# A change to a kernel

A Trainium2 kernel in raw Bass. Each change is traced through the code before it is run; then its result is given, and at the end why.

## The inputs

From the reference program:

~~~python
kernel_name = 'mk_adj_ffn_d2_adj_r2_5ee16c'
~~~

The reference program's inputs, by name, type and shape:

~~~text
x: float32 [1536, 128]
adj: int32 [1536, 1536]
L0_gnn_W: float32 [128, 128]
L0_gnn_bW: float32 [128]
L0_gnn_a1: float32 [16]
L0_gnn_a2: float32 [16]
L0_gnn_ab: float32 []
L0_ffn_gate_w: float32 [128, 16]
L0_ffn_gate_b: float32 [16]
L0_ffn_w1: float32 [16, 128, 256]
L0_ffn_w2: float32 [16, 128, 256]
L0_ffn_w3: float32 [16, 256, 128]
L1_gnn_W: float32 [128, 128]
L1_gnn_a_src: float32 [128, 1]
L1_gnn_a_dst: float32 [128, 1]
L1_ffn_route_id: int32 [64]
L1_ffn_Wi: float32 [256, 128]
L1_ffn_bi: float32 [256]
L1_ffn_Wr: float32 [2, 16, 256, 256]
L1_ffn_br: float32 [2, 16, 256]
L1_ffn_Ws: float32 [2, 1, 256, 256]
L1_ffn_bs: float32 [2, 1, 256]
L1_ffn_Wo: float32 [128, 256]
L1_ffn_bo: float32 [128]
~~~

## The kernel

This version passes the check below. Parts that the changes do not touch are left out, as marked.

~~~python
from contextlib import ExitStack
import concourse.bass as bass
from concourse import mybir
F32 = mybir.dt.float32
BF16 = mybir.dt.bfloat16
I32 = mybir.dt.int32
U32 = mybir.dt.uint32
ALU = mybir.AluOpType
ACT = mybir.ActivationFunctionType
AX = mybir.AxisListType.X
P = 128
N = 1536
T = N // P
C = 128
H = 8
D = C // H
D1 = D + 1
E = 16
HID = 256
KC = HID // P
PARTS = 3
SLOT_TILES = 40
GROUPS = 64
GT = N // GROUPS
# ... lines 25 to 27 left out
BIG = 2.0 ** 100
EPS = 1e-5
SLOPE = 0.2
K_ID, K_TRI, K_HM, K_IOTA, K_SLOT, K_FT = 0, 128, 256, 264, 280, 320
K_END = K_FT + FT
HS = 104
X_B, X_D, X_ONE = 0, PARTS * D1, 2 * PARTS * D1
R2 = 2 * D1
V1 = C + 1
VS = PARTS * V1 + 1
ST = 5
RING = 4
CW = 3 * P
LN_TILES = 3
LN_PARTS = T // LN_TILES
def layernorm(nc, signals, mem, n, variance, sync=None, pool_start=None, pool_end=None, dve_start=None,
              gap=None, dve_end=None, act_start=None, act_end=None, pe_start=None, product=None, pe_end=None,
              loaded=None, ident_in=None):
    xr, xn, xT, ident, st, mv, rstd, half, psum = mem
    scale, normed, turned, taken_a, taken_d, stats, var = signals
# ... lines 48 to 53 left out
    with nc.Block() as block:
        if sync is not None:
            @block.sync
            def _(sp):
                sync(sp)
        @block.vector
        def _(dve):
            if dve_start is not None:
                dve_start(dve)
            if loaded is not None:
                for q in range(3):
                    dve.wait_ge(loaded[q], 16)
# ... lines 66 to 72 left out
            for t in range(T):
                if t % LN_TILES == 0:
                    dve.wait_ge(scale, scales * n + (1 + 2 * (t // LN_TILES + 1)))
                nc.vector.tensor_scalar(xn[:, t, :], xr[:, t, :], mv[:, t, 0:1], rstd[:, t:t + 1],
                                        ALU.subtract, ALU.mult).then_inc(normed, 1)
# ... lines 78 to 82 left out
        def _(pool):
            if pool_start is not None:
                pool_start(pool)
            nc.gpsimd.memset(half[:], -0.5).then_inc(scale, 1)
            for p in range(LN_PARTS):
                part = slice(LN_TILES * p, LN_TILES * p + LN_TILES)
                variance(pool, p)
                nc.gpsimd.tensor_scalar(rstd[:, part], mv[:, part, 1], EPS, None, ALU.add).then_inc(scale, 1)
                pool.wait_ge(scale, scales * n + (2 + 2 * p))
                nc.gpsimd.tensor_tensor(rstd[:, part], rstd[:, part], half[:, part], ALU.pow).then_inc(scale, 1)
            if pool_end is not None:
                pool_end(pool)
        @block.tensor
        def _(pe):
            if pe_start is not None:
                pe_start(pe)
            if ident_in is not None:
                pe.wait_ge(ident_in, 16)
            for t in range(T):
                pe.wait_ge(normed, T * n + t + 1)
                last = nc.tensor.transpose(psum[:, t // 4, P * (t % 4):P * (t % 4) + P], xn[:, t, :], ident)
                if t % 4 == 3:
                    last.then_inc(turned, 1)
            if product is not None:
                for q in range(3):
                    third_taken(pe, q)
                    product(pe, q)
            if pe_end is not None:
                pe_end(pe)
        @block.scalar
        def _(act):
            if act_start is not None:
                act_start(act)
            for q in range(0, T // 4, 2):
                act.wait_ge(turned, 3 * n + q + 1)
                nc.scalar.activation(xT[:, 512 * q:512 * q + 512], psum[:, q, :], ACT.Copy).then_inc(taken_a, 1)
            if act_end is not None:
                act_end(act)
def build(nc, x, adjT, gW, gb, ga1, ga2, gab, gate_w, gate_b, w1, w2, w3, uW, uas, uad,
          route, WiT, bi, WrT, WsT, WoT, bo, consts, out):
    with ExitStack() as ctx:
# ... lines 124 to 141 left out
        def bump(kb, end):
            at = [kb * 1024]
# ... lines 144 to 152 left out
        psum = ctx.enter_context(nc.psum_tensor("psum", [P, 8, 512], F32))
        cst = sb("cst", [P, K_END], F32)
        xr = sb("xr", [P, T, C], F32)
        xn = sb("xn", [P, T, C], F32)
        xT = sb("xT", [P, N], F32)
        mT = sb("mT", [P, N], F32)
        hrow = sb("hrow", [P, T, C], F32)
# ... lines 160 to 164 left out
        onesf = sb("onesf", [P, P], F32)
        trib = sb("trib", [P, P], BF16)
        ident = cst[:, K_ID:K_ID + P]
        def keep_busy(pe, n, bank):
            with pe.Fori(0, n // 8) as _:
                for k in range(8):
                    nc.tensor.matmul(psum[:, bank, 0:P], onesb[:], onesb[:], start=True, stop=True,
                                     skip_group_check=True)
        ln_signals = [sem(f"ln_{x}") for x in (
            "scale", "normed", "turned", "taken_a", "taken_d", "stats", "var")]
        ln_mem = (xr, xn, xT, ident, st, mv, rstd, half, psum)
        s_bcast = nc.dram_tensor("si_rows", (H, N), F32, kind="Internal").ap()
        slots_in = nc.dram_tensor("slots_in", (SLOT_TILES * P, C), F32, kind="Internal").ap()
        slots_out = nc.dram_tensor("slots_out", (SLOT_TILES * P, C), F32, kind="Internal").ap()
        uW_sb = sb("uW_sb", [P, C], F32)
# ... lines 180 to 185 left out
        zeroed, zero_set = sem("zeroed"), sem("zero_set")
        zero = sb("zero", [P, C], F32)
        x_in, consts_in, weights_in = [sem(f"x_in{q}") for q in range(3)], sem("consts_in"), sem("weights_in")
        adj_in = [sem(f"adj_in{k}") for k in range(ST)]
        M = region(0, (T, N), BF16)
        MB = region(36, (T, N), BF16)
        siB = region(72, (2, N), F32)
        S = [region(84 + 3 * k, (N,), BF16) for k in range(4)]
        for whole in (mT[:, :], hrow[:, :, :].rearrange("p t c -> p (t c)"), xT[:, :]):
# ... lines 195 to 197 left out
        stage = region(84, (ST, N), I32)
        X = region(117, (T, H, HS), BF16)
        vr = ((region(136.5, (T * H, D1), F32), region(143, (T * H, D1), F32)),
              (region(152, (T * H, D1), F32), region(162.5, (T * H, D1), F32)))
        S34 = region(149.5, (T * H, R2), F32)
        YD = region(162.5, (T * H, D1), F32)
        early = bump(149.5, 152)
        gW_sb = early([P, C], F32)
        cols = sb("cols", [P, 8], F32)
        a16 = sb("a16", [P, 2 * H], F32)
        sc = sb("sc", [P, T, 2 * H], F32)
        gB = sb("gB", [P, 2 * H], F32)
        gcol = sb("gcol", [2 * H, 1], F32)
        gdiag = sb("gdiag", [2 * H, 2 * H], F32)
        srow = region(162.5, (N,), F32)
        sjg = early([P, T, H], F32)
        nsj = sb("nsj", [P, T, H], F32)
        tA = early([P, T, H], F32)
        tC = early([P, T, H], F32)
        fB = sb("fB", [P, T * H], F32)
        fD = early([P, T * H], F32)
        fA = sb("fA", [P, T * H], F32)
        fC = sb("fC", [P, T * H], F32)
        deg = sb("deg", [P, T], F32)
        emp = sb("emp", [P, T], F32)
        hsum = sb("hsum", [P, C], F32)
        si_in = [sem("si_in0"), sem("si_in1")]
        mb_made, dch = sem("mb_made"), sem("p1_dch")
        m_dve, m_act, m_pool = sem("m_dve"), sem("m_act"), sem("m_pool")
        def load_adjacency(sp, a, b):
            for t in range(a, b):
                if t >= ST:
                    sp.wait_ge(mb_made, t - ST + 1)
                sp.dma_start(stage[:, t % ST, :], adjT[P * t:P * t + P, :]).then_inc(adj_in[t % ST], 16)
        LATE = 8
        def masks(dve, a, b):
            for t in range(a, b):
                dve.wait_ge(adj_in[t % ST], 16 * (t // ST + 1))
                nc.vector.tensor_scalar(MB[:, t, :], stage[:, t % ST, :], 0.0, BIG, ALU.is_equal,
                                        ALU.mult).then_inc(mb_made, 1)
        ones_made = sem("ones_made")
        def load_first(sp):
            for q in range(3):
                sp.dma_start(xr[:, 4 * q:4 * q + 4, :],
                             x.rearrange("(t p) c -> p t c", p=P)[:, 4 * q:4 * q + 4, :]).then_inc(x_in[q], 16)
            sp.dma_start(cst[:], consts).then_inc(consts_in, 16)
            load_adjacency(sp, 0, 2)
            for dst, src in ((gW_sb[:], gW), (cols[:, 0:1], gb), (cols[:, 1:2], ga1), (cols[:, 2:3], ga2),
                             (cols[:, 3:4], gab.partition_broadcast(P))):
                sp.dma_start(dst, src).then_inc(weights_in, 16)
            load_adjacency(sp, 2, ST + 4)
# ... lines 249 to 254 stand in the diff
            if q == 0:
                pe.wait_ge(weights_in, 80)
# ... lines 257 to 402 stand in the diff
            "s_ready", "u_ready", "u_free", "acc_full", "acc_free", "y_full", "y_free"))
        Sv = S34.rearrange("p (t h) c -> p t h c", h=H)
        YDv = YD.rearrange("p (t h) c -> p t h c", h=H)
        x1_ready = sem("at_x1_ready")
        alike = region(143, (T, C), F32)
        U0 = 2 * T
        PAIRS = H // 2 - 1
        YT = (0, 5)
# ... lines 411 to 421 stand in the diff
                pool.wait_ge(y_free, T + 1)
                nc.gpsimd.tensor_scalar(emp[:], deg[:], 0.0, 1.0 / N, ALU.is_equal, ALU.mult)\
                    .then_inc(x1_ready, 1)
                pool.wait_ge(x1_ready, 2)
                nc.gpsimd.tensor_tensor(alike, hsum[:].unsqueeze(1).to_broadcast([P, T, C]),
                                        emp[:].unsqueeze(2).to_broadcast([P, T, C]), ALU.mult)\
                    .then_inc(x1_ready, 1)
                pool.wait_ge(x1_ready, 3)
                nc.gpsimd.tensor_tensor(xn[:], xn[:], alike, ALU.add).then_inc(x1_ready, 1)
# ... lines 431 to 437 stand in the diff
                        back = ACT_TILES[k - SR] + 1 if k >= SR else ACT_TILES[k - SR + NA] + 1 - T
                        act.wait_ge(u_ready, T * h + (U0 + back))
                        nc.scalar.activation(S[k % SR], siB[:, hh, :], ACT.Identity,
                                             bias=sc[:, t, bass.ds(h + H, 1)]).then_inc(s_ready, 1)
                head(0, 0, 0)
                with act.Fori(0, PAIRS) as i:
                    head(2 * i + 1, 1, i)
                    head(2 * i + 2, 0, i + 1)
                head(H - 1, 1, H // 2 - 1)
            @block.vector
            def _(dve):
                dve.sem_inc(u_ready, U0)
                dve.sem_inc(acc_free, 2)
                dve.sem_inc(y_free, 1)
                def take_y(m):
                    dve.wait_ge(y_full, m + 1)
                    yb = psum[:, 6, 0:H * 52].rearrange("p (h c) -> p h c", h=H)
                    nc.vector.tensor_reduce(
                        YDv[:, bass.ds(m, 1), :, :].squeeze(1),
                        yb[:, :, 0:PARTS * D1].rearrange("p h (k c) -> p h c k", k=PARTS), AX,
                        ALU.add)
                    nc.vector.tensor_copy(deg[:, bass.ds(m, 1)], yb[:, 0, 51:52]).then_inc(y_free, 1)
                def take_head(h, hh):
                    dve.wait_ge(acc_full, h + 1)
                    for b in range(3):
                        out_ = Sv[:, 4 * b:4 * b + 4, bass.ds(h, 1), :].squeeze(2)\
                            .rearrange("p t (f c) -> p t f c", f=2)
                        acc = psum[:, 3 * hh + b, :].rearrange("p (t c) -> p t c", t=4)
                        for f, at in enumerate((X_B, X_D)):
                            last = nc.vector.tensor_reduce(
                                out_[:, :, f, :], acc[:, :, at:at + PARTS * D1]
                                .rearrange("p t (k c) -> p t c k", k=PARTS), AX, ALU.add)
                    last.then_inc(acc_free, 1)
                def head(h, hh, trip, before, ys):
                    dve.wait_ge(si_in[hh], 16 * trip + 16)
                    for t in range(T):
                        if before is None and t >= LATE:
                            nc.vector.tensor_scalar(M[:, t, :], MB[:, t, :], 0.0, None, ALU.is_equal)\
                                .then_inc(m_dve, 1)
                        dve.wait_ge(u_free, T * h + (t + 1))
                        if t in ACT_TILES:
                            k = ACT_TILES.index(t)
                            dve.wait_ge(s_ready, NA * h + (k + 1))
                            nc.vector.tensor_tensor(U[:, t % 4, :], S[k % SR], MB[:, t, :],
                                                    ALU.is_gt).then_inc(u_ready, 1)
                        else:
                            nc.vector.scalar_tensor_tensor(
                                U[:, t % 4, :], siB[:, hh, :], nsj[:, t, bass.ds(h, 1)], M[:, t, :],
# ... lines 486 to 488 left out
                        if before is not None and t == 4:
                            take_head(before, 1 - hh)
# ... lines 491 to 497 left out
            def _(pe):
                pe.sem_inc(u_free, 4)
                def masked(m):
                    pe.wait_ge(y_free, m + 1)
                    for j in range(T):
                        y = nc.tensor.matmul(psum[:, 6, 0:H * 52], M[:, j, bass.ds(m * P, P)],
                                             X[:, j, :, X_D:X_D + 52], start=(j == 0), stop=(j == T - 1))
                    y.then_inc(y_full, 1)
                def head(h, hh, ys):
                    pe.wait_ge(acc_free, h + 1)
                    for t in range(T):
                        pe.wait_ge(u_ready, T * h + (U0 + t + 1))
                        for b in range(T):
                            last = nc.tensor.matmul(
                                psum[:, 3 * hh + b // 4, P * (b % 4):P * (b % 4) + 2 * PARTS * D1],
                                U[:, t % 4, P * b:P * b + P],
                                X[:, t, bass.ds(h, 1), 0:2 * PARTS * D1].squeeze(1),
                                start=(t == 0 and b % 4 == 0), stop=(t == T - 1), skip_group_check=True)
# ... lines 516 to 542 left out
        G, SMALL, STEPS, SKEW = T * H // 3, 8, 11, 3
# ... lines 544 to 550 left out
        with nc.Block() as block:
            @block.vector
            def _(dve):
# ... lines 554 to 570 left out
                def step(q, s_):
                    g, ts = slice(G * q, G * q + G), range(4 * q, 4 * q + 4)
# ... lines 573 to 605 left out
            def _(sp):
                for dst, src in ((gates_w[:], gate_w), (gates_b[:], gate_b.squeeze(0).partition_broadcast(P)),
                                 (route_i[:], route)):
                    sp.dma_start(dst, src).then_inc(gw_in, 16)
                for k, w in enumerate((w1, w2, w3)):
                    sp.dma_start(Wexp[:, :, HID * k:HID * k + HID], w).then_inc(w_in, 16)
                load_adjacency2(sp, 0, 6)
                sp.wait_ge(c2, done[Q - 1, 1])
                load_adjacency2(sp, 6, S2)
            @block.gpsimd
            def _(pool):
                for q in range(Q):
                    third = slice(4 * q, 4 * q + 4)
                    pool.wait_ge(c2, done[q, 9])
                    nc.gpsimd.tensor_scalar(rstd[:, third], mv[:, third, 1], EPS, None, ALU.add).then_inc(scale2, 1)
                    pool.wait_ge(scale2, 2 * q + 1)
                    nc.gpsimd.tensor_tensor(rstd[:, third], rstd[:, third], half[:, third], ALU.pow)\
                        .then_inc(scale2, 1)
            @block.tensor
            def _(pe):
# ... lines 626 to 642 left out
            def _(act):
                for q in range(Q):
                    act.wait_ge(c2, done[q, 5])
                    nc.scalar.activation(e1[:, G * q:G * q + G], tmp[:, G * q:G * q + G], ACT.Exp)\
                        .then_inc(elu_e, 1)
                for q in range(Q):
                    act.wait_ge(turned2, q + 1)
                    nc.scalar.activation(xT[:, 512 * q:512 * q + 512], psum[:, q, :], ACT.Copy).then_inc(taken2, 1)
# ... lines 651 to 685 left out
        with nc.Block() as block:
            @block.sync
            def _(sp):
                load_adjacency2(sp, S2, T)
            @block.tensor
            def _(pe):
# ... lines 692 to 712 left out
            def _(act):
                act.wait_ge(d_e2, 1)
                nc.scalar.activation(e2[:], e2[:], ACT.Exp).then_inc(e2_ready, 1)
                nc.scalar.preload_act_table(ACT.Silu)
            @block.vector
            def _(dve):
# ... lines 719 to 742 left out
                nc.vector.tensor_tensor(e2[:], mx[:, :, 1], mx[:, :, 0], ALU.subtract).then_inc(d_e2, 1)
# ... lines 744 to 781 left out
                nc.vector.tensor_reduce(gpos[:], grk[:], AX, ALU.add).then_inc(g_col, 1)
# ... lines 783 to 793 left out
            def _(pool):
                pool.wait_ge(pos_ready, 1)
                for t in range(T):
                    for k in range(2):
                        nc.gpsimd.indirect_dma_start(
                            slots_in, bass.IndirectOffsetOnAxis(ap=pos[:, k, t:t + 1].bitcast(U32), axis=0),
                            xn[:, t, :], None).then_inc(scattered[t // (T - 3)], 16)
                pool.wait_ge(scattered[0], 16 * (2 * T - 6))
                pool.wait_ge(scattered[1], 16 * 6)
# ... lines 803 to 813 left out
        with nc.Block() as block:
            @block.sync
            def _(sp):
                for k in range(RING):
                    sp.dma_start(xs[:, k, :], slots_v[:, k, :]).then_inc(xs_in[k], 16)
                with sp.Fori(0, SLOT_TILES // RING - 1) as i:
                    for k in range(RING):
                        sp.wait_ge(turned, RING * i + k + 1)
                        sp.dma_start(xs[:, k, :], slots_v[:, bass.ds(RING * i + (RING + k), 1), :].squeeze(1))\
                            .then_inc(xs_in[k], 16)
            @block.tensor
            def _(pe):
# ... lines 826 to 828 left out
                def turn(n, k, trip):
                    pe.wait_ge(xs_in[k], 16 * trip + 16)
                    pe.wait_ge(xt_ready, n + 1)
                    nc.tensor.transpose(psum[:, k % 2, 0:P], xs[:, k, :], ident).then_inc(turned, 1)
# ... lines 833 to 863 left out
            def _(act):
# ... lines 865 to 867 left out
                def turn(n, k):
                    act.wait_ge(turned, n + 1)
                    act.wait_ge(multiplied, n + 1)
                    nc.scalar.activation(xsT[:, k % 2, :], psum[:, k % 2, 0:P], ACT.Copy).then_inc(xt_ready, 1)
# ... lines 872 to 876 left out
                def outputs(n, k):
                    act.wait_ge(y_made, n + (RING + 1))
                    nc.scalar.activation(yall[:, bass.ds(n, 1), :].squeeze(1), psum[:, 4 + k % 2, 0:C],
                                         ACT.Copy).then_inc(y_ready, 1)
# ... lines 881 to 898 left out
                act.wait_ge(y_out, 16 * SLOT_TILES // RING)
            @block.vector
            def _(dve):
# ... lines 902 to 958 left out
        def scores(act, c, first=0, end=T):
            if c >= 2:
                act.wait_ge(z_used, c + 1)
            for t in range(first, end):
                nc.scalar.activation(U1[:, 1 - c % 2, t, :], fsB[:, CW * c:CW * c + CW], ACT.Identity,
                                     bias=fdc[:, t:t + 1]).then_inc(z_t, 1)
# ... lines 965 to 976 left out
        q_w, q_hTs, q_fs, q_fd, q_fc, q_hr, q_hsum, q_c, q_fac, q_hrs, q_fss, q_t, q_v, q_sa, q_sd, q_ones, \
            q_fcs, q_hs = (sem(f"p6_{n}") for n in ("w", "hTs", "fs", "fd", "fc", "hr", "hsum", "c", "fac",
# ... lines 979 to 984 left out
        def spread(pool):
            pool.wait_ge(u_in, 48)
            nc.gpsimd.tensor_scalar(uas_rep, onesf[:], ua_sb[:, 0:1], None, ALU.mult).then_inc(q_w, 1)
            nc.gpsimd.tensor_scalar(uad_rep, onesf[:], ua_sb[:, 1:2], None, ALU.mult).then_inc(q_w, 1)
# ... lines 989 to 992 left out
        def projected(act):
            for q in range(3):
                act.wait_ge(q_hT, q + 1)
                nc.scalar.activation(mT[:, 512 * q:512 * q + 512], psum[:, 3 + q, :], ACT.Copy).then_inc(q_hTs, 1)
        layernorm(nc, ln_signals, ln_mem, 1, lambda pool, p: pool.wait_ge(var3, LN_TILES * (p + 1)),
                  sync=preload_attention2, pool_start=gather, dve_start=combine,
                  act_start=lambda act: nc.scalar.preload_act_table(ACT.Exp),
                  product=project2, pool_end=spread, act_end=projected)
        with nc.Block() as block:
            @block.sync
            def _(sp):
                sp.dma_start(Wall, WrT).then_inc(wall_in, 16)
            @block.tensor
            def _(pe):
# ... lines 1007 to 1033 left out
            def _(act):
                for q in range(3):
                    act.wait_ge(q_hr, q + 1)
                    nc.scalar.activation(hrow[:, 4 * q:4 * q + 4, :].rearrange("p t c -> p (t c)"),
                                         psum[:, (6, 7, 4)[q], :], ACT.Copy).then_inc(q_hrs, 1)
                act.wait_ge(q_t, 1)
                nc.scalar.activation(f1[:, 3, :], fdg, ACT.Exp, scale=SLOPE).then_inc(q_fac, 1)
                nc.scalar.activation(f1[:, 1, :], fdg, ACT.Exp).then_inc(q_fac, 1)
                act.wait_ge(q_t, 3)
                nc.scalar.activation(f1[:, 0, :], tAC[:, 0, :], ACT.Exp).then_inc(q_fac, 1)
                nc.scalar.activation(f1[:, 2, :], tAC[:, 1, :], ACT.Exp).then_inc(q_fac, 1)
                for k, at in enumerate((VS, 0)):
                    act.wait_ge(q_v, 2 * (k + 1))
                    nc.scalar.activation(X1[:, :, at:at + V1], vr1[k][0], ACT.Copy).then_inc(q_sa, 1)
                for k, at in enumerate((VS, 0)):
                    act.wait_ge(q_sd, k + 1)
                    nc.scalar.activation(X1[:, :, at + V1:at + 2 * V1], vr1[k][1], ACT.Copy).then_inc(q_sa, 1)
                for q in range(3):
                    act.wait_ge(q_fs, q + 1)
                    nc.scalar.activation(fsB[:, 512 * q:512 * q + 512], psum[:, (5, 0, 1)[q], :],
                                         ACT.Copy).then_inc(q_fss, 1)
# ... lines 1055 to 1058 left out
                nc.scalar.activation(hsum[:], psum[:, 2, 0:C], ACT.Copy).then_inc(q_hs, 1)
            @block.vector
            def _(dve):
                for q in range(3):
                    dve.wait_ge(q_fd, q + 1)
                    nc.vector.tensor_reduce(gmax[:, q:q + 1], psum[:, q, :], AX, ALU.max).then_inc(q_c, 1)
                dve.wait_ge(q_c, 3)
                nc.vector.tensor_reduce(gmax[:, 3:4], gmax[:, 0:3], AX, ALU.max).then_inc(q_c, 1)
# ... lines 1067 to 1069 left out
                nc.vector.tensor_scalar(fdg, fc[:, :, 1], gmax[:, 3:4], None, ALU.subtract).then_inc(q_t, 1)
# ... lines 1071 to 1078 left out
                halves = tuple(zip(vr1, (f1[:, 3, :], f1[:, 1, :]), (VS, 0)))
                for k, ((v1, r1), f, at) in enumerate(halves):
# ... lines 1081 to 1083 left out
                    nc.vector.tensor_copy(v1[:, :, C], f).then_inc(q_v, 1)
                for k, ((v1, r1), f, at) in enumerate(halves):
                    dve.wait_ge(q_v, 2 * (k + 1))
                    dve.wait_ge(q_sa, k + 1)
                    nc.vector.tensor_tensor(r1, v1, X1[:, :, at:at + V1], ALU.subtract).then_inc(q_sd, 1)
                for k, ((v1, r1), f, at) in enumerate(halves):
                    dve.wait_ge(q_sd, k + 1)
                    dve.wait_ge(q_sa, k + 3)
                    nc.vector.tensor_tensor(X1[:, :, at + 2 * V1:at + 3 * V1], r1, X1[:, :, at + V1:at + 2 * V1],
                                            ALU.subtract).then_inc(q_sd, 1)
        CT = CW // P
        w_c, w_n, w_e, var4 = sem("p6_wc"), sem("p6_wn"), sem("p6_we"), sem("p6_var")
        def chunks_dve(dve):
# ... lines 1097 to 1107 left out
            def rows(c):
                ts = slice(CT * c, CT * c + CT)
# ... lines 1110 to 1126 left out
            def finish(c):
                ts = slice(CT * c, CT * c + CT)
# ... lines 1129 to 1137 left out
            for c in range(N // CW):
                hh, cols_ = c % 2, slice(CW * c, CW * c + CW)
                for h in range(2):
                    ts = slice(6 * h, 6 * h + 6)
# ... lines 1142 to 1157 left out
        def chunks_pe(pe):
            pe.sem_inc(z_used, 2)
            with pe.Fori(0, 2) as i:
                for hh in range(2):
                    for k in range(CT):
                        pe.wait_ge(z_g, 2 * CT * i + (CT * hh + k + 1))
                        for t in range(T):
                            if k == 0 and t % 6 == 0:
                                pe.wait_ge(z_v, 4 * i + (2 * hh + t // 6 + 1))
                            nc.tensor.matmul(psum[:, 2 * k, 0:VS], U1[:, 1 - hh, t, P * k:P * k + P],
                                             X1[:, t, 0:VS], start=(t == 0), stop=(t == T - 1),
                                             skip_group_check=True)
                            last = nc.tensor.matmul(psum[:, 2 * k + 1, 0:VS], V[hh][:, t, P * k:P * k + P],
                                                    X1[:, t, VS:2 * VS], start=(t == 0), stop=(t == T - 1),
                                                    skip_group_check=True)
# ... lines 1173 to 1177 left out
        def chunks_act(act):
            act.sem_inc(z_g, CT)
            def exps(c):
                ts = slice(CT * c, CT * c + CT)
# ... lines 1182 to 1185 left out
            for c in range(N // CW):
                for k in range(CT):
# ... lines 1188 to 1193 left out
                    nc.scalar.activation(g[:, 0:VS - 1], psum[:, 2 * k, 0:VS - 1], ACT.Copy,
                                         scale=f1[:, 0, n:n + 1])
                    nc.scalar.activation(g[:, VS - 1:2 * VS - 2], psum[:, 2 * k + 1, 0:VS - 1], ACT.Copy,
                                         scale=f1[:, 2, n:n + 1]).then_inc(z_g, 1)
# ... lines 1198 to 1220 left out
        GB = 8
# ... lines 1222 to 1234 left out
        def into_slots(kind, eng, first, relu, copy, done):
            eng.wait_ge(l_in, 80)
            for q in range(3):
                eng.wait_ge(m_h0p, KC * q + first + 1)
                relu(h0[:, first, 512 * q:512 * q + 512], psum[:, H0_BANKS[q][first], :])
                for b in range(first, GROUPS // GB, 2):
# ... lines 1241 to 1246 left out
                    for j in range(GB):
                        at = GT * (GB * b + j)
# ... lines 1249 to 1360 left out
            def _(dve):
                for b in range(0, GROUPS // GB, 2):
                    g = group_starts(mybir.EngineType.DVE, b)
                    for j in range(GB):
                        nc.vector.tensor_copy(h2[:, :, GT * (GB * b + j):GT * (GB * b + j) + GT],
                                              h2s[:, :, bass.ds(g[j], GT)]).then_inc(m_perm_d, 1)
                for q in range(3):
                    dve.wait_ge(m_out, q + 1)
                    nc.vector.tensor_tensor(xr[:, 4 * q:4 * q + 4, :], xr[:, 4 * q:4 * q + 4, :],
                                            psum[:, q, :].rearrange("p (t c) -> p t c", c=C),
                                            ALU.add).then_inc(m_rows, 1)
            @block.scalar
            def _(act):
                for b in range(1, GROUPS // GB, 2):
                    g = group_starts(mybir.EngineType.Activation, b)
                    for j in range(GB):
                        nc.scalar.activation(h2[:, :, GT * (GB * b + j):GT * (GB * b + j) + GT],
                                             h2s[:, :, bass.ds(g[j], GT)], ACT.Copy).then_inc(m_perm_a, 1)
            @block.tensor
            def _(pe):
                keep_busy(pe, 32, 7)
                for t in range(T):
                    if t % 3 == 0:
                        pe.wait_ge(m_perm_d, GROUPS // 2 + GB * (t // 3 + 1))
                        pe.wait_ge(m_perm_a, GROUPS // 2 + GB * (t // 3 + 1))
                    for m in range(KC):
                        last = nc.tensor.matmul(psum[:, t // 4, P * (t % 4):P * (t % 4) + P],
                                                h2[:, m, P * t:P * t + P], Wo_sb[:, m, :], start=(m == 0),
                                                stop=(m == KC - 1), skip_group_check=True)
                    if t % 4 == 3:
                        last.then_inc(m_out, 1)
            @block.sync
            def _(sp):
                out_v = out.rearrange("(t p) c -> p t c", p=P)
                for q in range(3):
                    sp.wait_ge(m_rows, q + 1)
                    sp.dma_start(out_v[:, 4 * q:4 * q + 4, :], xr[:, 4 * q:4 * q + 4, :]).then_inc(m_done, 16)
                sp.wait_ge(m_done, 48)
# ... lines 1399 to 1444 left out
~~~

## The check

Each version is built for the chip and then run in the instruction-level simulator with its race detector on. The run must end, and the outputs must be finite and agree with the reference within bounds. A version can fail by a data race, a semaphore race, a deadlock, NaN or inf, wrong values, a read of memory that it has not written, or a refusal by the build. The simulator fills memory that was never written with NaN and refuses most reads of bytes that still belong to an earlier tile.

## Change 1, to the kernel above

~~~diff
--- before.py
+++ after.py
@@ -249,6 +249,9 @@
         def make_ones(pool):
             nc.gpsimd.memset(onesb[:], 1.0).then_inc(ones_made, 1)
             nc.gpsimd.memset(onesf[:], 1.0).then_inc(ones_made, 1)
+        def start_busy(pe):
+            pe.wait_ge(ones_made, 1)
+            keep_busy(pe, 48, 7)
         def clear_zero(pool):
             nc.gpsimd.memset(zero[:], 0.0).then_inc(zero_set, 1)
         def project1(pe, q):
@@ -257,146 +260,146 @@
             nc.tensor.matmul(psum[:, 3 + q, :], gW_sb[:], xT[:, 512 * q:512 * q + 512], start=True, stop=True)\
                 .then_inc(hT_ps, 1)
         hT_ps = sem("p1_hT_ps")
-        layernorm(nc, ln_signals, ln_mem, 0,
-                  lambda pool, p: pool.wait_ge(ln_signals[-1], LN_TILES * (p + 1)), sync=load_first, pool_start=make_ones, pool_end=clear_zero,
-                  gap=lambda dve: masks(dve, 0, 2), dve_end=lambda dve: masks(dve, 2, 4), product=project1,
-                  loaded=x_in, ident_in=consts_in)
         a16_ready, hT_sb, hr_ps, sc_ps, sr_ps, g_ready, gB_ps, hsum_ps, sr_sb, sjg_ready, f_ready, hr_sb, \
             v_ready, split_a, split_d, si_out, hs_ready, sc_ready, ones_ready = (sem(f"p1_{n}") for n in (
                 "a16", "hT_sb", "hr_ps", "sc_ps", "sr_ps", "g", "gB_ps", "hsum_ps", "sr_sb", "sjg", "f",
                 "hr_sb", "v", "split_a", "split_d", "si_out", "hs", "sc", "ones"))
         Xg = X.rearrange("p t h c -> p (t h) c")
-        with nc.Block() as block:
-            @block.sync
-            def _(sp):
-                load_adjacency(sp, ST + 4, T)
-                sp.wait_ge(sr_sb, 3)
-                sp.dma_start(s_bcast, srow[0:H, :]).then_inc(si_out, 16)
-                sp.wait_ge(si_out, 16)
-                for hh in range(2):
-                    sp.dma_start(siB[:, hh, :], s_bcast[hh, :].partition_broadcast(P)).then_inc(si_in[hh], 16)
-                sp.wait_ge(zero_set, 1)
-                sp.dma_start(slots_in.rearrange("(s p) c -> p s c", p=P),
-                             zero[:].unsqueeze(1).to_broadcast([P, SLOT_TILES, C])).then_inc(zeroed, 16)
-                sp.wait_ge(zeroed, 16)
-            @block.gpsimd
-            def _(pool):
-                nc.gpsimd.memset(X[:, :, :, X_ONE:HS], 1.0).then_inc(ones_ready, 1)
-                nc.gpsimd.tensor_copy(trib[:], cst[:, K_TRI:K_TRI + P]).then_inc(ones_ready, 1)
-                for t in (0, 3, 6):
-                    pool.wait_ge(mb_made, t + 1)
-                    nc.gpsimd.tensor_scalar(M[:, t, :], MB[:, t, :], -1.0 / BIG, 1.0, ALU.mult,
-                                            ALU.add).then_inc(m_pool, 1)
-            @block.tensor
-            def _(pe):
-                pe.wait_ge(weights_in, 80)
-                pe.wait_ge(hT_sb, 3)
-                pe.wait_ge(a16_ready, 2)
-                for q in range(3):
-                    nc.tensor.matmul(psum[0:2 * H, q, :], a16[:], mT[:, 512 * q:512 * q + 512], start=True,
-                                     stop=True).then_inc(sr_ps, 1)
-                for t in range(T):
-                    last = nc.tensor.matmul(psum[:, 6, 2 * H * t:2 * H * t + 2 * H], mT[:, P * t:P * t + P],
-                                            a16[:], start=(t == 0), stop=True, skip_group_check=True)
-                last.then_inc(sc_ps, 1)
-                for t in range(T):
-                    last = nc.tensor.transpose(psum[:, 3 + t // 4, P * (t % 4):P * (t % 4) + P],
-                                               mT[:, P * t:P * t + P], ident)
-                    if t % 4 == 3:
-                        last.then_inc(hr_ps, 1)
-                pe.wait_ge(g_ready, 1)
-                nc.tensor.matmul(psum[:, 7, 0:2 * H], onesf[0:2 * H, :], gdiag[:], start=True,
-                                 stop=True).then_inc(gB_ps, 1)
-                pe.wait_ge(hr_sb, 3)
-                pe.wait_ge(sc_ready, 1)
-                for t in range(T):
-                    last = nc.tensor.matmul(psum[:, 6, 0:C], onesf[:], hrow[:, t, :], start=(t == 0),
-                                            stop=(t == T - 1))
-                last.then_inc(hsum_ps, 1)
-            @block.scalar
-            def _(act):
-                def adjacent(*ts):
-                    for t in ts:
-                        act.wait_ge(mb_made, t + 1)
-                        nc.scalar.activation(M[:, t, :], MB[:, t, :], ACT.Identity, scale=-1.0 / BIG,
-                                             bias=onesf[:, 0:1]).then_inc(m_act, 1)
-                for q in range(3):
-                    act.wait_ge(hT_ps, q + 1)
-                    nc.scalar.activation(mT[:, 512 * q:512 * q + 512], psum[:, 3 + q, :], ACT.Identity,
-                                         bias=cols[:, 0:1]).then_inc(hT_sb, 1)
-                for q in range(3):
-                    act.wait_ge(sr_ps, q + 1)
-                    nc.scalar.activation(srow[0:2 * H, 512 * q:512 * q + 512], psum[0:2 * H, q, :],
-                                         ACT.Identity, bias=cols[0:2 * H, 3:4]).then_inc(sr_sb, 1)
-                adjacent(1)
-                for q in range(3):
-                    act.wait_ge(hr_ps, q + 1)
-                    nc.scalar.activation(hrow[:, 4 * q:4 * q + 4, :].rearrange("p t c -> p (t c)"),
-                                         psum[:, 3 + q, :], ACT.Copy).then_inc(hr_sb, 1)
-                adjacent(2)
-                act.wait_ge(sjg_ready, 3)
-                flat = lambda a: a[:, :, :].rearrange("p t h -> p (t h)")
-                nc.scalar.activation(fD[:], flat(sjg), ACT.Exp, scale=SLOPE).then_inc(f_ready, 1)
-                nc.scalar.activation(fB[:], flat(sjg), ACT.Exp).then_inc(f_ready, 1)
-                nc.scalar.activation(fA[:], flat(tA), ACT.Exp).then_inc(f_ready, 1)
-                nc.scalar.activation(fC[:], flat(tC), ACT.Exp).then_inc(f_ready, 1)
-                for k, at in enumerate((X_D, X_B)):
-                    act.wait_ge(v_ready, 2 * (k + 1))
-                    nc.scalar.activation(Xg[:, :, at:at + D1], vr[k][0], ACT.Copy).then_inc(split_a, 1)
-                for k, at in enumerate((X_D, X_B)):
-                    act.wait_ge(split_d, k + 1)
-                    nc.scalar.activation(Xg[:, :, at + D1:at + 2 * D1], vr[k][1], ACT.Copy).then_inc(split_a, 1)
-                adjacent(4, 5, 7)
-                act.wait_ge(hsum_ps, 1)
-                nc.scalar.activation(hsum[:], psum[:, 6, 0:C], ACT.Copy).then_inc(hs_ready, 1)
-            @block.vector
-            def _(dve):
-                dve.wait_ge(weights_in, 80)
-                for k in range(2):
-                    nc.vector.tensor_scalar(a16[:, H * k:H * k + H], cst[:, K_HM:K_HM + H], cols[:, 1 + k:2 + k],
-                                            None, ALU.mult).then_inc(a16_ready, 1)
-                masks(dve, 4, 8)
-                dve.wait_ge(sr_sb, 3)
-                nc.vector.tensor_reduce(gcol[:], srow[0:2 * H, :], AX, ALU.max).then_inc(dch, 1)
-                dve.wait_ge(dch, 1)
-                nc.vector.tensor_scalar(gdiag[:], cst[0:2 * H, K_ID:K_ID + 2 * H], gcol[:], None,
-                                        ALU.mult).then_inc(g_ready, 1)
-                dve.wait_ge(sc_ps, 1)
-                nc.vector.tensor_copy(sc[:, :, :].rearrange("p t h -> p (t h)"),
-                                      psum[:, 6, 0:T * 2 * H]).then_inc(sc_ready, 1)
-                dve.wait_ge(gB_ps, 1)
-                nc.vector.tensor_copy(gB[:], psum[:, 7, 0:2 * H]).then_inc(dch, 1)
-                dve.wait_ge(dch, 2)
-                dve.wait_ge(sc_ready, 1)
-                g3 = gB[:, H:2 * H].unsqueeze(1).to_broadcast([P, T, H])
-                nc.vector.tensor_tensor(sjg[:], sc[:, :, H:2 * H], g3, ALU.subtract).then_inc(dch, 1)
-                nc.vector.tensor_tensor(tA[:], sc[:, :, 0:H], g3, ALU.add).then_inc(dch, 1)
-                nc.vector.tensor_scalar(nsj[:], sc[:, :, H:2 * H], -1.0, None, ALU.mult).then_inc(dch, 1)
-                dve.wait_ge(dch, 5)
-                nc.vector.tensor_scalar(sjg[:], sjg[:], cols[:, 3:4], None, ALU.add).then_inc(sjg_ready, 1)
-                nc.vector.tensor_scalar(tC[:], tA[:], SLOPE - 1.0, 0.0, ALU.mult, ALU.min).then_inc(sjg_ready, 1)
-                dve.wait_ge(sjg_ready, 2)
-                nc.vector.tensor_scalar(tA[:], tA[:], 1.0 - SLOPE, 0.0, ALU.mult, ALU.min).then_inc(sjg_ready, 1)
-                masks(dve, 8, 9)
-                dve.wait_ge(hr_sb, 3)
-                halves = tuple(zip(vr, (fD, fB), (X_D, X_B)))
-                for k, ((v, r), f, at) in enumerate(halves):
-                    dve.wait_ge(f_ready, k + 1)
-                    nc.vector.tensor_tensor(v[:, :, 0:D], hrow[:, :, :].rearrange("p t (h d) -> p (t h) d", h=H),
-                                            f[:].unsqueeze(2).to_broadcast([P, T * H, D]),
-                                            ALU.mult).then_inc(v_ready, 1)
-                    nc.vector.tensor_copy(v[:, :, D], f[:]).then_inc(v_ready, 1)
-                dve.wait_ge(si_out, 16)
-                for k, ((v, r), f, at) in enumerate(halves):
-                    dve.wait_ge(v_ready, 2 * (k + 1))
-                    dve.wait_ge(split_a, k + 1)
-                    nc.vector.tensor_tensor(r, v, Xg[:, :, at:at + D1], ALU.subtract).then_inc(split_d, 1)
-                for k, ((v, r), f, at) in enumerate(halves):
-                    dve.wait_ge(split_d, k + 1)
-                    dve.wait_ge(split_a, k + 3)
-                    nc.vector.tensor_tensor(Xg[:, :, at + 2 * D1:at + 3 * D1], r, Xg[:, :, at + D1:at + 2 * D1],
-                                            ALU.subtract).then_inc(split_d, 1)
-                masks(dve, 9, T)
+        def first_sync(sp):
+            load_first(sp)
+            load_adjacency(sp, ST + 4, T)
+            sp.wait_ge(sr_sb, 3)
+            sp.dma_start(s_bcast, srow[0:H, :]).then_inc(si_out, 16)
+            sp.wait_ge(si_out, 16)
+            for hh in range(2):
+                sp.dma_start(siB[:, hh, :], s_bcast[hh, :].partition_broadcast(P)).then_inc(si_in[hh], 16)
+        def first_pool(pool):
+            clear_zero(pool)
+            nc.gpsimd.memset(X[:, :, :, X_ONE:HS], 1.0).then_inc(ones_ready, 1)
+            pool.wait_ge(consts_in, 16)
+            nc.gpsimd.tensor_copy(trib[:], cst[:, K_TRI:K_TRI + P]).then_inc(ones_ready, 1)
+            for t in (0, 3, 6):
+                pool.wait_ge(mb_made, t + 1)
+                nc.gpsimd.tensor_scalar(M[:, t, :], MB[:, t, :], -1.0 / BIG, 1.0, ALU.mult,
+                                        ALU.add).then_inc(m_pool, 1)
+        def first_pe(pe):
+            pe.wait_ge(ones_made, 2)
+            pe.wait_ge(weights_in, 80)
+            pe.wait_ge(hT_sb, 3)
+            pe.wait_ge(a16_ready, 2)
+            for q in range(3):
+                nc.tensor.matmul(psum[0:2 * H, q, :], a16[:], mT[:, 512 * q:512 * q + 512], start=True,
+                                 stop=True).then_inc(sr_ps, 1)
+            for t in range(T):
+                last = nc.tensor.matmul(psum[:, 6, 2 * H * t:2 * H * t + 2 * H], mT[:, P * t:P * t + P],
+                                        a16[:], start=(t == 0), stop=True, skip_group_check=True)
+            last.then_inc(sc_ps, 1)
+            for t in range(T):
+                last = nc.tensor.transpose(psum[:, 3 + t // 4, P * (t % 4):P * (t % 4) + P],
+                                           mT[:, P * t:P * t + P], ident)
+                if t % 4 == 3:
+                    last.then_inc(hr_ps, 1)
+            pe.wait_ge(g_ready, 1)
+            nc.tensor.matmul(psum[:, 7, 0:2 * H], onesf[0:2 * H, :], gdiag[:], start=True,
+                             stop=True).then_inc(gB_ps, 1)
+            pe.wait_ge(hr_sb, 3)
+            pe.wait_ge(sc_ready, 1)
+            for t in range(T):
+                last = nc.tensor.matmul(psum[:, 6, 0:C], onesf[:], hrow[:, t, :], start=(t == 0),
+                                        stop=(t == T - 1))
+            last.then_inc(hsum_ps, 1)
+        def first_act(act):
+            act.wait_ge(weights_in, 80)
+            act.wait_ge(ones_made, 2)
+            def adjacent(*ts):
+                for t in ts:
+                    act.wait_ge(mb_made, t + 1)
+                    nc.scalar.activation(M[:, t, :], MB[:, t, :], ACT.Identity, scale=-1.0 / BIG,
+                                         bias=onesf[:, 0:1]).then_inc(m_act, 1)
+            for q in range(3):
+                act.wait_ge(hT_ps, q + 1)
+                nc.scalar.activation(mT[:, 512 * q:512 * q + 512], psum[:, 3 + q, :], ACT.Identity,
+                                     bias=cols[:, 0:1]).then_inc(hT_sb, 1)
+            for q in range(3):
+                act.wait_ge(sr_ps, q + 1)
+                nc.scalar.activation(srow[0:2 * H, 512 * q:512 * q + 512], psum[0:2 * H, q, :],
+                                     ACT.Identity, bias=cols[0:2 * H, 3:4]).then_inc(sr_sb, 1)
+            adjacent(1)
+            for q in range(3):
+                act.wait_ge(hr_ps, q + 1)
+                nc.scalar.activation(hrow[:, 4 * q:4 * q + 4, :].rearrange("p t c -> p (t c)"),
+                                     psum[:, 3 + q, :], ACT.Copy).then_inc(hr_sb, 1)
+            adjacent(2)
+            act.wait_ge(sjg_ready, 3)
+            flat = lambda a: a[:, :, :].rearrange("p t h -> p (t h)")
+            nc.scalar.activation(fD[:], flat(sjg), ACT.Exp, scale=SLOPE).then_inc(f_ready, 1)
+            nc.scalar.activation(fB[:], flat(sjg), ACT.Exp).then_inc(f_ready, 1)
+            nc.scalar.activation(fA[:], flat(tA), ACT.Exp).then_inc(f_ready, 1)
+            nc.scalar.activation(fC[:], flat(tC), ACT.Exp).then_inc(f_ready, 1)
+            for k, at in enumerate((X_D, X_B)):
+                act.wait_ge(v_ready, 2 * (k + 1))
+                nc.scalar.activation(Xg[:, :, at:at + D1], vr[k][0], ACT.Copy).then_inc(split_a, 1)
+            for k, at in enumerate((X_D, X_B)):
+                act.wait_ge(split_d, k + 1)
+                nc.scalar.activation(Xg[:, :, at + D1:at + 2 * D1], vr[k][1], ACT.Copy).then_inc(split_a, 1)
+            adjacent(4, 5, 7)
+            act.wait_ge(hsum_ps, 1)
+            nc.scalar.activation(hsum[:], psum[:, 6, 0:C], ACT.Copy).then_inc(hs_ready, 1)
+        def first_dve(dve):
+            dve.wait_ge(weights_in, 80)
+            dve.wait_ge(consts_in, 16)
+            for k in range(2):
+                nc.vector.tensor_scalar(a16[:, H * k:H * k + H], cst[:, K_HM:K_HM + H], cols[:, 1 + k:2 + k],
+                                        None, ALU.mult).then_inc(a16_ready, 1)
+            masks(dve, 0, 4)
+            dve.wait_ge(sr_sb, 3)
+            nc.vector.tensor_reduce(gcol[:], srow[0:2 * H, :], AX, ALU.max).then_inc(dch, 1)
+            dve.wait_ge(dch, 1)
+            nc.vector.tensor_scalar(gdiag[:], cst[0:2 * H, K_ID:K_ID + 2 * H], gcol[:], None,
+                                    ALU.mult).then_inc(g_ready, 1)
+            masks(dve, 4, 5)
+            dve.wait_ge(sc_ps, 1)
+            nc.vector.tensor_copy(sc[:, :, :].rearrange("p t h -> p (t h)"),
+                                  psum[:, 6, 0:T * 2 * H]).then_inc(sc_ready, 1)
+            dve.wait_ge(gB_ps, 1)
+            nc.vector.tensor_copy(gB[:], psum[:, 7, 0:2 * H]).then_inc(dch, 1)
+            dve.wait_ge(dch, 2)
+            dve.wait_ge(sc_ready, 1)
+            g3 = gB[:, H:2 * H].unsqueeze(1).to_broadcast([P, T, H])
+            nc.vector.tensor_tensor(sjg[:], sc[:, :, H:2 * H], g3, ALU.subtract).then_inc(dch, 1)
+            nc.vector.tensor_tensor(tA[:], sc[:, :, 0:H], g3, ALU.add).then_inc(dch, 1)
+            nc.vector.tensor_scalar(nsj[:], sc[:, :, H:2 * H], -1.0, None, ALU.mult).then_inc(dch, 1)
+            dve.wait_ge(dch, 5)
+            nc.vector.tensor_scalar(sjg[:], sjg[:], cols[:, 3:4], None, ALU.add).then_inc(sjg_ready, 1)
+            nc.vector.tensor_scalar(tC[:], tA[:], SLOPE - 1.0, 0.0, ALU.mult, ALU.min).then_inc(sjg_ready, 1)
+            dve.wait_ge(sjg_ready, 2)
+            nc.vector.tensor_scalar(tA[:], tA[:], 1.0 - SLOPE, 0.0, ALU.mult, ALU.min).then_inc(sjg_ready, 1)
+            masks(dve, 5, 7)
+            dve.wait_ge(hr_sb, 3)
+            halves = tuple(zip(vr, (fD, fB), (X_D, X_B)))
+            for k, ((v, r), f, at) in enumerate(halves):
+                dve.wait_ge(f_ready, k + 1)
+                nc.vector.tensor_tensor(v[:, :, 0:D], hrow[:, :, :].rearrange("p t (h d) -> p (t h) d", h=H),
+                                        f[:].unsqueeze(2).to_broadcast([P, T * H, D]),
+                                        ALU.mult).then_inc(v_ready, 1)
+                nc.vector.tensor_copy(v[:, :, D], f[:]).then_inc(v_ready, 1)
+            masks(dve, 7, 8)
+            dve.wait_ge(si_out, 16)
+            for k, ((v, r), f, at) in enumerate(halves):
+                dve.wait_ge(v_ready, 2 * (k + 1))
+                dve.wait_ge(split_a, k + 1)
+                nc.vector.tensor_tensor(r, v, Xg[:, :, at:at + D1], ALU.subtract).then_inc(split_d, 1)
+            for k, ((v, r), f, at) in enumerate(halves):
+                dve.wait_ge(split_d, k + 1)
+                dve.wait_ge(split_a, k + 3)
+                nc.vector.tensor_tensor(Xg[:, :, at + 2 * D1:at + 3 * D1], r, Xg[:, :, at + D1:at + 2 * D1],
+                                        ALU.subtract).then_inc(split_d, 1)
+            masks(dve, 8, T)
+        layernorm(nc, ln_signals, ln_mem, 0,
+                  lambda pool, p: pool.wait_ge(ln_signals[-1], LN_TILES * (p + 1)),
+                  sync=first_sync, pool_start=make_ones, pool_end=first_pool, dve_end=first_dve,
+                  act_end=first_act, pe_start=start_busy, product=project1, pe_end=first_pe,
+                  loaded=x_in, ident_in=consts_in)
         ACT_TILES = [1, 2, 3, 4, 5, 7, 8, 9, 10, 11]
         NA = len(ACT_TILES)
         s_ready, u_ready, u_free, acc_full, acc_free, y_full, y_free = (sem(f"at_{n}") for n in (
@@ -411,11 +414,15 @@
         with nc.Block() as block:
             @block.sync
             def _(sp):
+                sp.wait_ge(zero_set, 1)
+                sp.dma_start(slots_in.rearrange("(s p) c -> p s c", p=P),
+                             zero[:].unsqueeze(1).to_broadcast([P, SLOT_TILES, C])).then_inc(zeroed, 16)
                 with sp.Fori(0, PAIRS) as i:
                     for hh in range(2):
                         sp.wait_ge(u_ready, 2 * T * i + (U0 + T * (hh + 1)))
                         sp.dma_start(siB[:, hh, :], s_bcast[bass.ds(2 * i + (hh + 2), 1), :].squeeze(0)
                                      .partition_broadcast(P)).then_inc(si_in[hh], 16)
+                sp.wait_ge(zeroed, 16)
             @block.gpsimd
             def _(pool):
                 nc.gpsimd.tensor_scalar(xr[:], xr[:], -1.0, None, ALU.add).then_inc(x1_ready, 1)
@@ -431,7 +438,6 @@
                 pool.wait_ge(x1_ready, 4)
             @block.scalar
             def _(act):
-                nc.scalar.preload_act_table(ACT.Exp)
                 def head(h, hh, trip):
                     act.wait_ge(si_in[hh], 16 * trip + 16)
                     for k, t in enumerate(ACT_TILES):
~~~

### Trace

1. The diff, in order.
 - Adds `start_busy`: a wait on `ones_made`, then `keep_busy(pe, 48, 7)` into PSUM bank 7.
 - Removes the first `layernorm` call and the block after it. The bodies become `first_sync`, `first_pool`, `first_pe`, `first_act` and `first_dve`, passed to one `layernorm` call, so the barrier between them goes.
 - Adds waits on `consts_in`, `weights_in` and `ones_made`. The `masks` split moves from 0-2, 2-4, 4-8, 8-9, 9-12 to 0-4, 4-5, 5-7, 7-8, 8-12.
 - The `zero` to `slots_in` DMA and its `zeroed` wait move into the attention block.
 - `preload_act_table(ACT.Exp)` leaves that block.

2. Warm-up. Pool issues `memset(onesb[:], 1.0)` first, raising `ones_made` to 1, then `onesf`, raising it to 2. Could the wait for 1 be met by the second memset? The Trainium skill's GPSIMD page has each core take its share of N+1 only after its share of N, so the second cannot be complete on all cores before the first. The loop runs 48 // 8 = 6 trips of 8 matmuls, each writing `psum[:, 7, 0:128]` with `start=True`, and nobody reads them. Bank 7 is next written by the `gB` matmul on the same engine, and the skill's PSUM page says matmuls start and complete in program order. DVE reads bank 7 only after `gB_ps` reaches 1, which that matmul increments. No conflict.

3. What the lost barrier ordered, by producer.
 - `cst`: DVE has `dve.wait_ge(consts_in, 16)`, Pool `pool.wait_ge(consts_in, 16)`, PE the `ident_in` wait.
 - `cols`, `gW_sb`: five DMAs of 16 make 80. DVE, ACT and PE each wait for 80, the full sum, so no partial count passes.
 - `onesf`: ACT uses it as the bias in `adjacent`, behind `act.wait_ge(ones_made, 2)`. PE uses it in the `gB` and `hsum` products, behind its own wait for 2.
 - `X[:, :, :, 102:104]`: the Pool memset is disjoint from the 0:102 columns ACT and DVE write, and attention reads it past a remaining block end.
 Every cross-block read has a named wait.

4. PSUM banks 0 to 2. Transposes fill them, ACT takes q = 0 and 2, DVE takes q = 1. `first_pe` then writes `psum[0:2 * H, q, :]` in the same banks. Could ACT or DVE still be reading? PE calls `third_taken(pe, q)` for q = 0, 1, 2 before each `project1`; its body is left out, but its name and the `taken_a`/`taken_d` signals fit the evacuations. In addition, `hT_sb` at 3 needs ACT to have finished its own two copies, ACT being FIFO. `project1` reads all of `xT`, so DVE's copy must be covered there already.

5. Banks 3 to 6. `project1` writes 3, 4, 5; ACT copies each to `mT` and raises `hT_sb`. The transposes into 3 to 5 come after `hT_sb` reaches 3, so all three reads are complete. ACT's `hrow` copy of bank 3 waits for `hr_ps` 1, given after t = 3, when PE has gone to bank 4. Bank 6: scores, then `sc_ps`, DVE's copy raises `sc_ready`, and PE waits for it before `hsum`. Each reuse has its handshake.

6. Adjacency ring, ST = 5. SP loads t = 0..4 without waiting; t = 5, 6, 7, 8 wait for `mb_made` 1, 2, 3, 4; t = 9, 10, 11 for 5, 6, 7. DVE now makes its first mask only after LayerNorm, so is there a cycle? The x, constant, weight and first adjacency loads all precede SP's first blocking wait at t = 5, hence DVE reaches `masks(dve, 0, 4)` and `mb_made` becomes 4. Slot 0 carries t = 0, 5, 10 at counts 16, 32, 48; t = 5 goes out only after mask 0 consumed t = 0, so increments do not mix.

7. Deadlock, run across the engines.
 - DVE waits for `sr_sb` 3. ACT gives it after `hT_sb` and PE's `sr_ps`, which needs `a16_ready` 2, made before the masks. No mask is needed from DVE beyond this point for it.
 - ACT `adjacent(1)` needs `mb_made` 2: it is 4. DVE gives `g_ready`, makes mask 4 (5 now), and takes `sc_ps` and `gB_ps`. PE's transposes before `gB` need nothing more than `hT_sb`.
 - ACT `adjacent(2)` needs 3. `sjg_ready` 3 comes from DVE before `masks(dve, 5, 7)`, whose t = 5, 6 loads waited for 1 and 2. The count becomes 7.
 - SP's last load, t = 11, waits for 7, so SP passes to `sr_sb`, `s_bcast` and `si_out`.
 - DVE makes `v` and mask 7 (8), then waits for `si_out` 16. With 7 already given, SP can deliver.
 - ACT's `adjacent(4, 5, 7)` needs 5, 6, 8, all reached. Pool's 0, 3, 6 need 1, 4, 7. Masks 8 to 11 finish the ring.
 There is no cycle. An unseen line is where `dve_end` is called; the former hook also waited on adjacency there.

8. Memory regions now live during LayerNorm. `srow` is at 162.5 KiB for 6 KiB. The second residual `vr[1][1]` starts there too, but DVE's `si_out` wait stands before any residual, and gcol's read of `srow` is earlier still. `early` holds 512 + 4 × 384 = 2048 bytes from 149.5, to 151.5, below `vr[1][0]` at 152; `vr[0][1]` ends at 149.375. `stage` ends at 114, `X` runs from 117 to 136.5. `xT`, `mT`, `hrow` are separate tensors, reused as score buffers only after the block end.

9. DVE read-after-write chain: `dch` goes gcol 1, gB 2, then sjg, tA, nsj to 5; the waits 1, 2, 5 are kept, as are `sjg_ready` 2 and 3. The `masks` calls do not touch `dch`.

10. Zero DMA. Pool sets `zero_set` in `first_pool`; SP waits for it in attention, and the final `zeroed` wait for 16 precedes that block's end. The scatter into `slots_in` is in a later block. `zero` has its own buffer, with no other write printed. The two first `siB` loads remain unwaited at block end, but ACT and DVE wait for `si_in` 16 in attention.

11. The preload. Attention uses Identity, and `first_act` runs Exp itself; per the skill's ScalarE page a load is placed before every activation that needs one. Only time is affected.

12. Weighing. The riskiest new access is `first_pe` reusing LayerNorm's banks without a barrier; `pe.wait_ge(hT_sb, 3)` after `third_taken` closes it. The mask schedule was the next risk, and its counts are always reached. The forecast is a pass, with a small remainder for the omitted hook lines.

Verdict before the run: it passes the check (chance of passing: 89 in 100).

### Result

The version passed the check.

## Why change 1 passed

A near version failed with a data race:

~~~text
RaceCondition: Single-core race (core 0)
READ(cst) without proper synchronization with prior op WRITE(cst) that updates consts_in to 16, but this READ only waited on consts_in >= 0. The prior op is SDMA packets on HWDGE queue of SP (qSPDynamicHW) engines 0,1,2,3,4,5,6,7,8,9,10,11,12,13,14,15 (#3 on engine 0).
Prior Instruction I-55 :  SP DMACopy out=[dt.float32@cst_set:[[346, 128], [1, 346]]] in=[dt.float32@in_consts_set:[[346, 128], [1, 346]]] queue=qSPDynamicHW mode=Copy oob_is_err=True cce_op=AluOpType.bypass single_packet=False ant_dge_precooked=True  update:S[consts_in]+=16
[cut]
~~~

From that version to this one:

~~~diff
--- before.py
+++ after.py
@@ -277,4 +277,5 @@
             clear_zero(pool)
             nc.gpsimd.memset(X[:, :, :, X_ONE:HS], 1.0).then_inc(ones_ready, 1)
+            pool.wait_ge(consts_in, 16)
             nc.gpsimd.tensor_copy(trib[:], cst[:, K_TRI:K_TRI + P]).then_inc(ones_ready, 1)
             for t in (0, 3, 6):
@@ -283,4 +284,5 @@
                                         ALU.add).then_inc(m_pool, 1)
         def first_pe(pe):
+            pe.wait_ge(ones_made, 2)
             pe.wait_ge(weights_in, 80)
             pe.wait_ge(hT_sb, 3)
@@ -308,4 +310,6 @@
             last.then_inc(hsum_ps, 1)
         def first_act(act):
+            act.wait_ge(weights_in, 80)
+            act.wait_ge(ones_made, 2)
             def adjacent(*ts):
                 for t in ts:
@@ -344,4 +348,5 @@
         def first_dve(dve):
             dve.wait_ge(weights_in, 80)
+            dve.wait_ge(consts_in, 16)
             for k in range(2):
                 nc.vector.tensor_scalar(a16[:, H * k:H * k + H], cst[:, K_HM:K_HM + H], cols[:, 1 + k:2 + k],
~~~

The change joins two blocks, so the block end that stood between the load of `cst` and its later readers is gone. The easiest place to break is Pool: in `first_pool` it copies `cst[:, K_TRI:K_TRI + P]` into `trib` right after two memsets, and nothing else printed on Pool's queue waits for that load. The line `pool.wait_ge(consts_in, 16)` closes it, 16 being the full count of the one DMA that writes `cst`.

The near version lacks that line and also `dve.wait_ge(consts_in, 16)`. Its message names a read of `cst` that "only waited on consts_in >= 0", against the SP DMA that updates `consts_in` to 16. The part printed does not name the reader; the Pool copy is the likely candidate, since it lacks the wait there. PE is covered by `ident_in=consts_in`.

The other added waits are on other producers: `weights_in` 80 on ACT for `cols`, `ones_made` 2 on PE and ACT for `onesf`. No run shows those missing alone: not run.

The rule comes from the message, and the Trainium skill's DMA page agrees: data has landed only at the full increment. In the kernel before the change, the readers stood in the block after `layernorm`, whose PE had waited for `consts_in`.

On a chip. No chip run of this version is shown, and a pass in the simulator leaves that open.

The trace in hindsight. The forecast was right, and step 3 decided it: it names the producer waits that replace the lost block end, including both on `consts_in`. The last step ranks PSUM reuse as the riskiest access, whereas the near version failed on `cst`; that is a ranking, and step 3 had closed the real place.

The sum in step 8 stands on recount: `gW_sb` is 512, and `sjg`, `tA`, `tC`, `fD` are 384 each bytes, which gives 2048, and 149.5 KiB plus 2 KiB is 151.5, as stated. 

Steps 4 and 7 rested on left-out lines: the body of `third_taken` and the place where `dve_end` is called. The pass settles both for the simulator.

To carry over. When two blocks are merged into one, list each buffer that a DMA or another engine fills in the first and check that every engine reading it in the second now comes behind a wait that covers that producer, for a DMA its full count.
